# A change to a kernel

A Trainium2 kernel in Tile. Each change is traced through the code before it is run; then its result is given, and at the end why.

## The inputs

The reference program's inputs, by name, type and shape:

~~~text
x: float32 [16, 128, 32, 32]
L0_conv_w_qkv: float32 [1536, 128]
L0_conv_b_qkv: float32 [1536]
L0_conv_w_out: float32 [128, 512]
L0_conv_b_out: float32 [128]
L1_conv_w1: float32 [128, 128, 3, 3]
L1_conv_w2: float32 [128, 128, 3, 3]
L1_conv_gamma1: float32 [128]
L1_conv_beta1: float32 [128]
L1_conv_gamma2: float32 [128]
L1_conv_beta2: float32 [128]
~~~

## The kernel

This version passes the check below.

~~~python
from contextlib import ExitStack
import concourse.bass as bass
import concourse.tile as tile
from concourse import bass_isa, mybir
from concourse.bass import ts
from concourse.masks import make_identity
from concourse._compat import with_exitstack
F32 = mybir.dt.float32
BF16 = mybir.dt.bfloat16
AF = mybir.ActivationFunctionType
ALU = mybir.AluOpType
AX = mybir.AxisListType
PSUM = bass.MemoryType.PSUM
NH = 4
A_LEVELS = 15.0
W_LEVELS = 7.0
BN_EPS = 1e-5
ALPHA_EPS = 1e-12
MAGIC = 12582912.0
@with_exitstack
def attention_then_quantized_convs(
    ctx: ExitStack,
    tc: tile.TileContext,
    x: bass.AP,
    wqkv: bass.AP,
    bqkv: bass.AP,
    woT: bass.AP,
    bo: bass.AP,
    cw1: bass.AP,
    cw2: bass.AP,
    bnp: bass.AP,
    out: bass.AP,
):
    nc = tc.nc
    B, C, N = x.shape
    P = 128
    assert C == P
    HALF = 512
    NHF = N // HALF
    NCH = N // P
    NPR = NCH // 2
    QCH = HALF // P
    VW = 132
    W = 32
    H = N // W
    NTAP = 9
    RPH = HALF // W
    RSPLIT = RPH + 1
    qscale = float(C) ** -0.5
    const = ctx.enter_context(tc.tile_pool(name="const", bufs=1))
    xres = ctx.enter_context(tc.tile_pool(name="xres", bufs=1))
    A_sb = const.tile([P, NH, P], F32, name="A_sb")
    M_sb = const.tile([P, NH, P], F32, name="M_sb")
    u_sb = const.tile([P, NH], F32, name="u_sb")
    bo2 = const.tile([P, 1], F32, name="bo2")
    bnp_sb = const.tile([P, 4], F32, name="bnp_sb")
    wq = [const.tile([P, NTAP, P], BF16, name=f"wq{n}") for n in range(2)]
    s2 = [const.tile([P, 1], F32, name=f"s2_{n}") for n in range(2)]
    sg = [const.tile([P, 1], F32, name=f"sg{n}") for n in range(2)]
    be = [const.tile([P, 1], F32, name=f"be{n}") for n in range(2)]
    zeros = const.tile([P, P], BF16, name="zeros")
    nc.vector.memset(zeros, 0.0)
    vaug = [const.tile([P, NCH, VW], F32, name=f"vaug{i}") for i in range(2)]
    for t in vaug:
        nc.gpsimd.memset(t[:, :, P : P + 1], 1.0)
    ident = const.tile([P, P], F32, name="ident")
    make_identity(nc, ident)
    NDIR = 2
    NWIN = B - NDIR
    def new_pad(pool, i):
        t = pool.tile([P, H + 2, W + 2], BF16, name=f"pad{i}")
        nc.gpsimd.memset(t, 0.0)
        return t
    pads = [new_pad(const, i) for i in range(NDIR)]
    TH, TW = H // 2, W // 2
    NT = TH * TW
    EVEN = TW + 1
    wpad = const.tile([P, H + 2, W + 4], BF16, name="wpad")
    nc.gpsimd.memset(wpad, 0.0)
    U = const.tile([P, 4, 4, P], BF16, name="U")
    stats = [
        const.tile([P, B * NHF - 1, nc.vector.BN_STATS_DIM], F32, name=f"stats{n}")
        for n in range(2)
    ]
    RFIRST = 8
    LROWS = 4
    few = [const.tile([P, 15], F32, name=f"few{n}") for n in range(2)]
    xt = [xres.tile([P, N], F32, name=f"x{b}") for b in range(B)]
    dram = ctx.enter_context(tc.tile_pool(name="dram", bufs=1, space=bass.MemoryType.DRAM))
    y_dram = [dram.tile([P, N], F32, name=f"y_dram{b}") for b in range(NWIN)]
    sp = ctx.enter_context(tc.tile_pool(name="s", bufs=3))
    ps_s = ctx.enter_context(tc.tile_pool(name="ps_s", bufs=2, space=PSUM))
    ps_o = ctx.enter_context(tc.tile_pool(name="ps_o", bufs=2, space=PSUM))
    ps_m = ctx.enter_context(tc.tile_pool(name="ps_m", bufs=2, space=PSUM))
    def keep_busy(n, what):
        ps = ps_m.tile([P, QCH, P], F32, tag="mm", name=f"psz_{what}")
        for _ in range(n):
            nc.tensor.matmul(ps, lhsT=zeros, rhs=zeros.unsqueeze(1).broadcast_to([P, QCH, P]), start=True, stop=True)
    def quantize(pool, pad, src, scale, bias, r0=0, rows=H, tag="qt"):
        t = pool.tile([P, rows * W], F32, tag=tag, name="qt")
        nc.scalar.activation(t, src[:, r0 * W : (r0 + rows) * W], AF.Relu, bias=bias, scale=scale)
        nc.vector.tensor_scalar(t, t, A_LEVELS, MAGIC, ALU.min, ALU.add)
        nc.vector.tensor_scalar(
            pad[:, 1 + r0 : 1 + r0 + rows, 1 : W + 1],
            t.rearrange("p (h w) -> p h w", w=W),
            MAGIC,
            None,
            ALU.subtract,
        )
    def conv(pos, n, pad, y, halves=range(NHF)):
        last = B * NHF - 1
        for k in (pos * NHF + hf for hf in halves):
            top = k % NHF * RPH
            groups = [(0, RPH - LROWS, last), (RPH - LROWS, RPH, last + 1)]
            if k < last:
                groups = [(0, RPH, k)]
            for lo, hi, g in groups:
                pool, tag = ((ps_s, "s"), (ps_m, "mm"), (ps_o, "o"))[g % 3]
                ps = pool.tile([P, (hi - lo) * W], F32, tag=tag, name=f"psc{n}_{g}")
                mid = RFIRST if n == 1 and k == 0 else hi
                for r0, r1 in ((lo, mid), (mid, hi)):
                    for tap in range(NTAP if r0 < r1 else 0):
                        dy, dx = divmod(tap, 3)
                        nc.tensor.matmul(
                            ps[:, (r0 - lo) * W : (r1 - lo) * W].rearrange("p (h w) -> p h w", w=W),
                            lhsT=wq[n][:, tap, :],
                            rhs=pad[:, top + dy + r0 : top + dy + r1, dx : dx + W],
                            start=(tap == 0),
                            stop=(tap == NTAP - 1),
                        )
                i = 3 + 6 * (g - last)
                nc.vector.bn_stats(stats[n][:, g, :] if g < last else few[n][:, i : i + 6], ps)
                nc.scalar.copy(y[:, (top + lo) * W : (top + hi) * W], ps)
    in_order = ctx.enter_context(ExitStack())
    in_order.enter_context(tc.manual_schedule(engines={mybir.EngineType.PE}))
    with ExitStack() as ph:
        pool = lambda name, bufs, **kw: ph.enter_context(tc.tile_pool(name=name, bufs=bufs, **kw))
        qp = pool("q", 4)
        mp = pool("m", 2)
        accp = pool("acc", 3)
        smp = pool("small", 4)
        wp = pool("wprep", 1)
        win = pool("win", 1)
        w_sb = sp.tile([P, NCH, HALF], F32, tag="s", name="w_sb").rearrange("p k n -> p (k n)")
        wqkv_sb = w_sb[:, 0 : NH * 3 * P].rearrange("p (h w i) -> p h w i", h=NH, w=3)
        wo_sb = w_sb[:, NH * 3 * P : NH * 4 * P].rearrange("p (h o) -> p h o", h=NH)
        bqkv_sb = wp.tile([P, NH, 3], F32, name="bqkv_sb")
        bo_sb = wp.tile([P, 1], F32, name="bo_sb")
        raws = [win.tile([P, NTAP, P], F32, tag=t, name=f"raw{t}") for t in ("T", "V")]
        nc.sync.dma_start(out=wqkv_sb[:, 0, 0:2, :], in_=wqkv[:, 0, 0:2, :])
        nc.scalar.dma_start(out=bqkv_sb, in_=bqkv)
        for f in range(NHF):
            nc.sync.dma_start(out=xt[0][:, ts(f, HALF)], in_=x[0][:, ts(f, HALF)])
        nc.scalar.dma_start(out=wqkv_sb[:, 0, 2, :], in_=wqkv[:, 0, 2, :])
        nc.scalar.dma_start(out=wo_sb, in_=woT)
        nc.scalar.dma_start(out=wqkv_sb[:, 1:NH], in_=wqkv[:, 1:NH])
        nc.scalar.dma_start(out=bo_sb, in_=bo)
        nc.scalar.dma_start(out=bnp_sb, in_=bnp)
        for b in range(1, B):
            nc.sync.dma_start(out=xt[b], in_=x[b])
            if b < 3:
                cw = (cw1, cw2)[b - 1]
                nc.sync.dma_start(out=raws[b - 1], in_=cw)
        def behind(f):
            return lambda *a, **kw: tc.keep_in_program_order(f(*a, **kw))
        vtt, vts = behind(nc.vector.tensor_tensor), behind(nc.vector.tensor_scalar)
        vbn, sact, scp = (
            behind(f) for f in (nc.vector.bn_stats, nc.scalar.activation, nc.scalar.copy)
        )
        def fold_qk(h):
            ps = ps_m.tile([P, P + 1], F32, tag="mm", name=f"psA{h}")
            wk = wqkv_sb[:, h, 1, :]
            nc.tensor.matmul(ps[:, 0:P], lhsT=wqkv_sb[:, h, 0, :], rhs=wk, start=True, stop=True)
            nc.tensor.matmul(
                ps[:, P : P + 1], lhsT=wk, rhs=bqkv_sb[:, h, 0:1], start=True, stop=True
            )
            nc.vector.tensor_copy(A_sb[:, h, :], ps[:, 0:P])
            nc.vector.tensor_copy(u_sb[:, h : h + 1], ps[:, P : P + 1])
        def fold_vo(h):
            ps = ps_m.tile([P, P], F32, tag="mm", name=f"psM{h}")
            nc.tensor.matmul(
                ps, lhsT=wqkv_sb[:, h, 2, :], rhs=wo_sb[:, h, :], start=True, stop=True
            )
            nc.scalar.copy(M_sb[:, h, :], ps)
        def fold_bias():
            ps = ps_m.tile([P, 1], F32, tag="mm", name="psb")
            for h in range(NH):
                nc.tensor.matmul(
                    ps,
                    lhsT=wo_sb[:, h, :],
                    rhs=bqkv_sb[:, h, 2:3],
                    start=(h == 0),
                    stop=(h == NH - 1),
                )
            nc.vector.tensor_tensor(bo2, ps, bo_sb, ALU.add)
        def conv_weights(n, mult, wscale):
            raw = raws[n].rearrange("p t o -> p (t o)")
            pmax = wp.tile([P, 1], F32, name=f"pmax{n}")
            tc.keep_in_program_order(
                nc.vector.tensor_reduce(pmax, raw, AX.X, ALU.max, apply_absolute_value=True)
            )
            alpha = wp.tile([P, 1], F32, name=f"alpha{n}")
            nc.gpsimd.partition_all_reduce(alpha, pmax, P, bass_isa.ReduceOp.max)
            nc.vector.tensor_scalar(alpha, alpha, ALPHA_EPS, None, ALU.add)
            ralpha = wp.tile([P, 1], F32, name=f"ralpha{n}")
            nc.vector.reciprocal(ralpha, alpha)
            nc.vector.tensor_scalar(raw, raw, ralpha, 1.0, ALU.mult, ALU.min)
            nc.vector.tensor_scalar(raw, raw, -1.0, W_LEVELS, ALU.max, ALU.mult)
            nc.vector.tensor_scalar(raw, raw, MAGIC, None, ALU.add)
            nc.vector.tensor_scalar(
                wq[n].rearrange("p t o -> p (t o)"), raw, MAGIC, wscale, ALU.subtract, ALU.mult
            )
            s = wp.tile([P, 1], F32, name=f"s{n}")
            nc.vector.tensor_scalar(
                s, alpha, 1.0 / (A_LEVELS * W_LEVELS * wscale), None, ALU.mult
            )
            nc.vector.tensor_tensor(s2[n], s, s, ALU.mult)
            nc.vector.tensor_scalar(
                sg[n], bnp_sb[:, 2 * n : 2 * n + 1], s, mult, ALU.mult, ALU.mult
            )
            nc.vector.tensor_scalar(
                be[n], bnp_sb[:, 2 * n + 1 : 2 * n + 2], mult, None, ALU.mult
            )
        def winograd_weights():
            w = wq[0].rearrange("p (dy dx) o -> p dy dx o", dx=3)
            r = win.tile([P, 4, 3, P], F32, tag="T", name="wrow")
            t = win.tile([P, 4, P], F32, tag="cd", name="wsum")
            tt, tsc = nc.vector.tensor_tensor, nc.vector.tensor_scalar
            vtt(t[:, 0:3], w[:, 0], w[:, 2], ALU.add)
            tt(r[:, 1], t[:, 0:3], w[:, 1], ALU.add)
            tt(r[:, 2], t[:, 0:3], w[:, 1], ALU.subtract)
            tsc(r[:, 0], w[:, 0], 2.0, None, ALU.mult)
            tsc(r[:, 3], w[:, 2], -2.0, None, ALU.mult)
            rf = r.rearrange("p i dx o -> p (i dx) o")
            tsc(rf, rf, 0.25, None, ALU.mult)
            tt(t, r[:, :, 0], r[:, :, 2], ALU.add)
            tt(U[:, :, 1], t, r[:, :, 1], ALU.add)
            tt(U[:, :, 2], t, r[:, :, 1], ALU.subtract)
            tsc(U[:, :, 0], r[:, :, 0], 2.0, None, ALU.mult)
            tsc(U[:, :, 3], r[:, :, 2], -2.0, None, ALU.mult)
        wino = {}
        def win_quantize(b):
            t = win.tile([P, N], F32, tag="cd", name=f"wqt{b}")
            sact(t, xt[b], AF.Relu, scale=A_LEVELS)
            vts(t, t, A_LEVELS, MAGIC, ALU.min, ALU.add)
            dst = wpad[:, 1 : H + 1, :].rearrange("p h (e k) -> p h k e", e=2)[:, :, 0:TW, :]
            vts(
                dst, t.rearrange("p (h k e) -> p h k e", k=TW, e=2), MAGIC, None, ALU.subtract
            )
        def win_rows(b, i):
            if i == 0:
                wino["R"] = win.tile([P, 4, TH, 2 * EVEN], BF16, tag="R", name=f"R{b}")
            d = wpad[:, :, 0 : 2 * EVEN].rearrange("p (h e) c -> p e h c", e=2)
            d0, d1, d2, d3 = d[:, 0, 0:TH], d[:, 1, 0:TH], d[:, 0, 1:], d[:, 1, 1:]
            in0, in1, op = (
                (d0, d2, ALU.subtract), (d1, d2, ALU.add), (d2, d1, ALU.subtract), (d1, d3, ALU.subtract),
            )[i]
            vtt(wino["R"][:, i], in0, in1, op)
        def win_columns(b, j):
            if j == 0:
                wino["V"] = win.tile([P, 4, 4 * TH, TW], BF16, tag="V", name=f"V{b}")
            r = wino["R"].rearrange("p i h c -> p (i h) c")
            d1, d3 = r[:, :, 0:TW], r[:, :, 1 : TW + 1]
            d0, d2 = r[:, :, EVEN : EVEN + TW], r[:, :, EVEN + 1 : EVEN + 1 + TW]
            in0, in1, op = (
                (d0, d2, ALU.subtract), (d1, d2, ALU.add), (d2, d1, ALU.subtract), (d1, d3, ALU.subtract),
            )[j]
            vtt(wino["V"][:, j], in0, in1, op)
        WORDER = (1, 2, 0, 3)
        def win_products(b, g):
            jj, second = divmod(g, 2)
            if g == 0:
                wino["T"] = win.tile([P, 4, 2, NT], F32, tag="T", name=f"T{b}")
            j = WORDER[jj]
            ps = ps_m.tile([P, 2, NT], F32, tag="mm", name=f"psw_{b}_{g}")
            for k, i in enumerate((0, 3) if second else (1, 2)):
                nc.tensor.matmul(
                    ps[:, k, :],
                    lhsT=U[:, i, j, :],
                    rhs=wino["V"][:, j, ts(i, TH), :],
                    start=True,
                    stop=True,
                )
            T = wino["T"][:, jj]
            if second:
                vtt(T, ps, T, ALU.add)
            else:
                m1 = win.tile([P, NT], F32, tag="m1", name=f"wm1_{b}_{g}")
                scp(m1, ps[:, 0, :])
                vtt(T[:, 0], ps[:, 1, :], m1, ALU.add)
                vtt(T[:, 1], m1, ps[:, 1, :], ALU.subtract)
        def win_inverse(b, step):
            T = wino["T"]
            if step == 0:
                wino["cd"] = win.tile([P, 2, 2, NT], F32, tag="cd", name=f"wcd{b}")
                wino["y"] = win.tile([P, N], F32, tag="y", name=f"wy{b}")
            cd, y = wino["cd"], wino["y"]
            if step < 2:
                op = (ALU.add, ALU.subtract)[step]
                vtt(cd[:, step], T[:, 0], T[:, 1], op)
            elif step < 4:
                e = step - 2
                vtt(
                    y.rearrange("p (h a w e) -> p e a h w", a=2, w=TW, e=2)[:, e],
                    cd[:, e].rearrange("p a (h w) -> p a h w", w=TW),
                    T[:, 2 + e].rearrange("p a (h w) -> p a h w", w=TW),
                    ALU.add,
                )
            else:
                for hf in range(NHF):
                    vbn(stats[0][:, b * NHF + hf, :], y[:, ts(hf, HALF)])
                nc.sync.dma_start(out=y_dram[b], in_=y)
        def win_step(u, j):
            b, r = divmod(u - PER - LAG, PER)
            if not 0 <= b < NWIN:
                return
            if r == 0 and j == 3:
                win_quantize(b)
            elif r == 1:
                win_rows(b, j)
            elif r == 2:
                win_columns(b, j)
            elif 3 <= r < 7 and j % 2 == 1:
                win_products(b, 2 * (r - 3) + j // 2)
            elif r == 7:
                win_inverse(b, j)
                if j == 3:
                    win_inverse(b, 4)
        units = [(b, h, f) for b in range(B) for h in range(NH) for f in range(NHF)]
        st, mall, qt, acc = {}, {}, {}, {}
        def project_q(b, h, f):
            ps = ps_m.tile([P, HALF], F32, tag="mm", name=f"psq_{b}_{h}_{f}")
            nc.tensor.matmul(
                ps, lhsT=A_sb[:, h, :], rhs=xt[b][:, ts(f, HALF)], start=True, stop=True
            )
            q = qp.tile([P, HALF], F32, tag="q", name=f"q_{b}_{h}_{f}")
            nc.vector.tensor_scalar(q, ps, u_sb[:, h : h + 1], qscale, ALU.add, ALU.mult)
            qt[b, h, f] = q
        def project_v(b, h, f):
            ps = ps_m.tile([P, QCH, P], F32, tag="mm", name=f"psv_{b}_{h}_{f}")
            for i in range(QCH):
                nc.tensor.matmul(
                    ps[:, i, :],
                    lhsT=xt[b][:, ts(QCH * f + i, P)],
                    rhs=M_sb[:, h, :],
                    start=True,
                    stop=True,
                )
            nc.scalar.copy(vaug[h % 2][:, QCH * f : QCH * (f + 1), 0:P], ps)
        run = {}
        def scores(u, j):
            b, h, f = units[u]
            if j == 0:
                st[u] = sp.tile([P, NCH, HALF], F32, tag="s", name=f"s_{u}")
            ps = ps_s.tile([P, 2, HALF], F32, tag="s", name=f"pss_{u}_{j}")
            for i in range(2):
                nc.tensor.matmul(
                    ps[:, i, :],
                    lhsT=xt[b][:, ts(2 * j + i, P)],
                    rhs=qt[b, h, f],
                    start=True,
                    stop=True,
                )
            nc.scalar.copy(st[u][:, 2 * j : 2 * j + 2, :], ps)
            if j == 1:
                run[u] = mp.tile([P, 2, HALF], F32, tag="run", name=f"run_{u}")
                nc.vector.tensor_tensor(run[u], ps, st[u][:, 0:2, :], ALU.max)
            elif j > 1:
                nc.vector.tensor_tensor(run[u], ps, run[u], ALU.max)
            if j == NPR - 1:
                r = run.pop(u)
                m1 = mp.tile([P, HALF], F32, tag="m1", name=f"m1_{u}")
                nc.vector.tensor_tensor(m1, r[:, 0, :], r[:, 1, :], ALU.max)
                mall[u] = mp.tile([P, HALF], F32, tag="mall", name=f"mall_{u}")
                nc.gpsimd.partition_all_reduce(mall[u], m1, P, bass_isa.ReduceOp.max)
        def shift(u, j):
            t = st[u][:, 2 * j : 2 * j + 2, :]
            m = mall[u].unsqueeze(1).broadcast_to([P, 2, HALF])
            op = vtt if u < LAG else nc.vector.tensor_tensor
            if u == 0 and j == NPR - 1:
                op = nc.gpsimd.tensor_tensor
            op(t, t, m, ALU.subtract)
        def exponentials(u, j0, n):
            t = st[u][:, 2 * j0 : 2 * (j0 + n), :]
            nc.scalar.activation(t, t, AF.Exp)
        pso = {}
        def attend(u, i):
            b, h, f = units[u]
            if i % 2 == 0:
                pso[u] = ps_o.tile([P, 2, VW], F32, tag="o", name=f"pso_{u}_{i}")
            ps = pso[u]
            for k in range(NCH):
                nc.tensor.matmul(
                    ps[:, i % 2, 0 : P + 1],
                    lhsT=st[u][:, k, ts(i, P)],
                    rhs=vaug[h % 2][:, k, 0 : P + 1],
                    start=(k == 0),
                    stop=(k == NCH - 1),
                )
            if h == 0 and i == 0:
                acc[b, f] = accp.tile([P, QCH, P], F32, tag="acc", name=f"acc_{b}_{f}")
            if i % 2 == 1:
                rinv = smp.tile([P, 2], F32, tag="rinv", name=f"rinv_{u}_{i}")
                nc.vector.reciprocal(rinv, ps[:, :, P])
                for k in range(2):
                    a = acc[b, f][:, i - 1 + k, :]
                    if h == 0:
                        nc.vector.tensor_scalar(
                            a, ps[:, k, 0:P], rinv[:, k : k + 1], None, ALU.mult
                        )
                    else:
                        nc.vector.scalar_tensor_tensor(
                            a, ps[:, k, 0:P], rinv[:, k : k + 1], a, ALU.mult, ALU.add
                        )
        def residual(b, f, i0=0, num=QCH):
            a = acc[b, f]
            ps = ps_m.tile([P, num * P], F32, tag="mm", name=f"psr_{b}_{f}_{i0}")
            for i in range(num):
                nc.tensor.transpose(ps[:, ts(i, P)], a[:, i0 + i, :], ident)
            dst = xt[b][:, f * HALF + i0 * P : f * HALF + (i0 + num) * P]
            nc.vector.scalar_tensor_tensor(dst, ps, bo2, dst, ALU.add, ALU.add)
        n = len(units)
        LAG = 2
        PER = NH * NHF
        keep_busy(5, "start")
        fold_qk(0)
        keep_busy(2, "fold")
        for f in range(NHF):
            project_q(0, 0, f)
        for u in range(n + LAG):
            for j in range(NPR):
                if u < n:
                    scores(u, j)
                if u == 0:
                    if j == 0:
                        fold_vo(0)
                        fold_qk(1)
                    else:
                        fold_vo(j)
                        if j + 1 < NH:
                            fold_qk(j + 1)
                        else:
                            fold_bias()
                if 0 <= u - 1 < n and j in (1, 2):
                    per = 1 if u in (1, n) else 2
                    for k in range(2 * j - 2, 2 * j, per):
                        for i in range(k, k + per):
                            shift(u - 1, i)
                        exponentials(u - 1, k, per)
                if u < n and j == 0 and u + NHF < n:
                    project_q(*units[u + NHF])
                if u < n and j == 2 and u not in (2, 3):
                    project_v(*units[u])
                    if u == 1:
                        project_v(*units[2])
                        project_v(*units[3])
                if u == n + 1 and j == 0:
                    conv(B - 2, 0, pads[NDIR - 2], ydir[:, NDIR - 2, :], (0,))
                if u >= LAG:
                    attend(u - LAG, j)
                    pb, ph_, pf = units[u - LAG]
                    if j == 1 and pf == 0 and ph_ == 0 and pb > 0:
                        residual(pb - 1, 1)
                    if j == 1 and pf == 1 and ph_ == NH - 1:
                        residual(pb, 0)
                        if pb == B - 1:
                            residual(pb, 1, 0, QCH // 2)
                win_step(u, j)
            if u in (8, 10):
                conv_weights(u // 2 - 4, (A_LEVELS, 1.0)[u // 2 - 4], (4.0, 1.0)[u // 2 - 4])
            if u == 9:
                winograd_weights()
            b, r = divmod(u - PER - LAG, PER)
            if NWIN <= b < B and r == 2:
                quantize(win, pads[b - NWIN], xt[b], A_LEVELS, 0.0, tag="y")
            if u == n:
                ydir = sp.tile([P, NDIR, N], F32, tag="s", name="ydir")
                dummy = const.tile([P, 1], F32, name="dummy")
                nc.scalar.activation(dummy, st[n - 1][:, NCH - 1, 0:1], AF.Sqrt)
            if u >= LAG:
                st.pop(u - LAG)
        last, pad = B - 1, pads[NDIR - 1]
        quantize(win, pad, xt[last], A_LEVELS, 0.0, 0, RSPLIT, tag="y")
        residual(last, 1, QCH // 2, QCH // 2)
        conv(last - 1, 0, pads[NDIR - 2], ydir[:, NDIR - 2, :], (1,))
        quantize(win, pad, xt[last], A_LEVELS, 0.0, RSPLIT, H - RSPLIT, tag="cd")
        conv(last, 0, pad, ydir[:, NDIR - 1, :])
    yp = ctx.enter_context(tc.tile_pool(name="y", bufs=1))
    tp = ctx.enter_context(tc.tile_pool(name="tmp", bufs=3))
    NPAD = 6
    pads += [new_pad(yp, i) for i in range(len(pads), NPAD)]
    NGR = B * NHF
    def bn_params(n):
        new = lambda what, k=1: const.tile([P, k], F32, name=f"{what}{n}")
        part, mv = new("part", 2), new("mv", 2)
        count = float((NGR - 1) * HALF)
        nc.vector.memset(few[n][:, 0:1], count)
        nc.vector.bn_aggr(part, stats[n].rearrange("p g s -> p (g s)"))
        nc.vector.tensor_copy(few[n][:, 1:2], part[:, 0:1])
        nc.vector.tensor_scalar(few[n][:, 2:3], part[:, 1:2], count, None, ALU.mult)
        nc.vector.bn_aggr(mv, few[n])
        mean, var = mv[:, 0:1], mv[:, 1:2]
        v, rt, r, t, rs, scale, ns, bias = (
            new(x) for x in ("v", "rt", "r", "t", "rs", "scale", "ns", "bias")
        )
        nc.vector.tensor_scalar(v, var, s2[n], BN_EPS, ALU.mult, ALU.add)
        nc.scalar.activation(rt, v, AF.Sqrt)
        nc.vector.reciprocal(r, rt)
        nc.vector.tensor_scalar(t, r, r, v, ALU.mult, ALU.mult)
        nc.vector.tensor_scalar(rs, r, sg[n], None, ALU.mult)
        nc.vector.tensor_scalar(t, t, -0.5, 1.5, ALU.mult, ALU.add)
        nc.vector.tensor_scalar(ns, t, rs, -1.0, ALU.mult, ALU.mult)
        nc.vector.tensor_scalar(scale, t, rs, None, ALU.mult)
        nc.vector.tensor_scalar(bias, mean, ns, be[n], ALU.mult, ALU.add)
        return scale, bias
    ys = {NWIN + i: ydir[:, i, :] for i in range(NDIR)}
    for b0 in range(0, NWIN, 4):
        k = min(4, NWIN - b0)
        if b0 < 8:
            t = sp.tile([P, k, N], F32, tag="s", name=f"yback{b0}")
        else:
            t = yp.tile([P, k, N], F32, name=f"yback{b0}")
        for b in range(b0, b0 + k):
            nc.sync.dma_start(out=t[:, b - b0, :], in_=y_dram[b])
            ys[b] = t[:, b - b0, :]
    keep_busy(12, "norm")
    scale1, bias1 = bn_params(0)
    order = [*range(NWIN, B), *range(NWIN)]
    for i, b in enumerate(order):
        pad = pads[(NDIR + i) % NPAD]
        if i == 0:
            for r0, r1 in ((0, RFIRST + 1), (RFIRST + 1, RSPLIT), (RSPLIT, H)):
                quantize(tp, pad, ys[b], scale1, bias1, r0, r1 - r0)
        else:
            quantize(tp, pad, ys[b], scale1, bias1)
        conv(i, 1, pad, ys[b])
    scale2, bias2 = bn_params(1)
    for i, b in enumerate(order):
        parts = 2 if i == 0 else 1
        for k in range(parts):
            sl = ts(k, N // parts)
            t = ys[b][:, sl]
            nc.scalar.activation(t, t, AF.Identity, bias=bias2, scale=scale2)
            nc.vector.tensor_tensor(t, t, xt[b][:, sl], ALU.add)
            nc.sync.dma_start(out=out[b][:, sl], in_=t)
def kernel(
    x,
    L0_conv_w_qkv,
    L0_conv_b_qkv,
    L0_conv_w_out,
    L0_conv_b_out,
    L1_conv_w1,
    L1_conv_w2,
    L1_conv_gamma1,
    L1_conv_beta1,
    L1_conv_gamma2,
    L1_conv_beta2,
):
    import numpy as np
    import concourse.bacc as bacc
    from concourse.bass_utils import run_bass_kernel_spmd
    x = np.asarray(x)
    b, c, h, w = x.shape
    wqkv = np.asarray(L0_conv_w_qkv).reshape(NH, 3, c, c)
    bqkv = np.asarray(L0_conv_b_qkv).reshape(NH, 3, c)
    wo = np.asarray(L0_conv_w_out).reshape(c, c, NH)
    taps = lambda v: np.asarray(v).reshape(c, c, 9).transpose(1, 2, 0)
    bn = (L1_conv_gamma1, L1_conv_beta1, L1_conv_gamma2, L1_conv_beta2)
    laid = {
        "x": x.reshape(b, c, h * w),
        "wqkv": wqkv.transpose(2, 0, 1, 3),
        "bqkv": bqkv.transpose(2, 0, 1),
        "woT": wo.transpose(1, 2, 0),
        "bo": np.asarray(L0_conv_b_out).reshape(c, 1),
        "cw1": taps(L1_conv_w1),
        "cw2": taps(L1_conv_w2),
        "bnp": np.stack([np.asarray(v) for v in bn], axis=1),
    }
    nc = bacc.Bacc("TRN2", target_bir_lowering=False, num_devices=1)
    arrays, args = {}, []
    for name, a in laid.items():
        a = np.ascontiguousarray(a)
        arrays[f"in_{name}_dram"] = a
        args.append(
            nc.dram_tensor(
                f"in_{name}_dram", a.shape, mybir.dt.from_np(a.dtype), kind="ExternalInput"
            ).ap()
        )
    args.append(nc.dram_tensor("out_0_dram", (b, c, h * w), F32, kind="ExternalOutput").ap())
    with tile.TileContext(nc, schedule_with_timeline_sim=True) as tc:
        attention_then_quantized_convs(tc, *args)
    r = run_bass_kernel_spmd(nc, [arrays], core_ids=[0])
    return r.results[0]["out_0_dram"].reshape(b, c, h, w)
~~~

## The check

Each version is built for the chip and then run in the instruction-level simulator with its race detector on. The run must end, and the outputs must be finite and agree with the reference within bounds. A version can fail by a data race, a semaphore race, a deadlock, NaN or inf, wrong values, a read of memory that it has not written, or a refusal by the build. The simulator fills memory that was never written with NaN and refuses most reads of bytes that still belong to an earlier tile. Tile gives a tile its slot at its first write; tiles of one tag take their slots in the order in which the code first writes them, while other ready work may be reordered; a deadlock over slots is found when the kernel is built. The race detector takes semaphore waits and drains, with what follows from them, as order. Queue order serves between TensorE's matmuls and transposes, except in the row-tile case below; on another engine it does not order a compute instruction's write after an earlier compute instruction's read, whatever the distance. It also counts as data races, when nothing orders them, two engines on one PSUM bank and 32-partition quadrant, reads included; two matmuls from different row tiles of one tiling mode into one bank and quadrant; and two Pool instructions in which different Q7 cores both read or both write the same 16 partitions, the cores being counted from each operand's start partition. A wait on an engine's compute instruction covers its earlier compute instructions. Most reads of SBUF or PSUM bytes last written under another tensor's name are refused, padding included.

## Change 1, to the kernel above

~~~diff
--- before.py
+++ after.py
@@ -422,6 +422,16 @@
         n = len(units)
         LAG = 2
         PER = NH * NHF
+        folds = {
+            (0, 0): [(fold_qk, 1)],
+            (0, 1): [(fold_vo, 0)],
+            (0, 2): [(fold_qk, 2)],
+            (0, 3): [(fold_vo, 1)],
+            (1, 1): [(fold_qk, 3)],
+            (1, 3): [(fold_vo, 2)],
+            (2, 1): [(fold_vo, 3)],
+            (2, 3): [(fold_bias,)],
+        }
         keep_busy(5, "start")
         fold_qk(0)
         keep_busy(2, "fold")
@@ -431,23 +441,15 @@
             for j in range(NPR):
                 if u < n:
                     scores(u, j)
-                if u == 0:
-                    if j == 0:
-                        fold_vo(0)
-                        fold_qk(1)
-                    else:
-                        fold_vo(j)
-                        if j + 1 < NH:
-                            fold_qk(j + 1)
-                        else:
-                            fold_bias()
+                for fold, *head in folds.get((u, j), ()):
+                    fold(*head)
                 if 0 <= u - 1 < n and j in (1, 2):
                     per = 1 if u in (1, n) else 2
                     for k in range(2 * j - 2, 2 * j, per):
                         for i in range(k, k + per):
                             shift(u - 1, i)
                         exponentials(u - 1, k, per)
-                if u < n and j == 0 and u + NHF < n:
+                if j == (1 if u == 0 else 0) and u + NHF < n:
                     project_q(*units[u + NHF])
                 if u < n and j == 2 and u not in (2, 3):
                     project_v(*units[u])
~~~

### Trace

1. The hunks, in order.
 - Hunk 1 adds the dict `folds`, mapping `(u, j)` to fold calls. It touches no buffer itself, but it sets when `wqkv_sb`, `wo_sb`, `A_sb`, `u_sb`, `M_sb`, `bo2` and the `ps_m` tag "mm" are used.
 - Hunk 2a replaces the `if u == 0` block by `for fold, *head in folds.get((u, j), ())`. Folds now run in units 0, 1 and 2.
 - Hunk 2b moves `project_q(*units[u + NHF])` from j = 0 to j = 1 for u = 0, and drops `u < n`. It touches "mm" and the `qp` tag "q".

2. Sizes. The old block calls `fold_vo(j)` for j = 1 to 3 and must cover four heads, so NPR = 4, NCH = 8, N = 1024, NHF = 2. Then H = 32, NT = 256, and a `win_products` tile of 2 x 256 fp32 fills one 2 KiB bank, which agrees. `w_sb` holds 8 x 512 = 4096 fp32 per partition, and the weights use 4 x 4 x 128 = 2048 of them.

3. The dict: are all folds present? `fold_qk` 1, 2, 3 plus the direct `fold_qk(0)`; `fold_vo` 0, 1, 2, 3; `fold_bias` once. `for fold, *head` gives `[1]` for `(fold_qk, 1)` and an empty list for `(fold_bias,)`, so `fold(*head)` has the right arguments. No name is shadowed. Closed.

4. Is `A_sb` written before each `project_q`? At u = 0, j = 1, `units[2]` = (0, 1, 0) reads head 1, folded at (0, 0). At u = 1, j = 0, `units[3]` is head 1 too. At u = 2, j = 0, `units[4]` is head 2, folded at (0, 2). At u = 4, `units[6]` is head 3, folded at (1, 1). `scores(2, 0)` reads `qt[0, 1, 0]`, made at (0, 1). The dropped `u < n` follows from `u + NHF < n`. Every read comes after its writer in program order.

5. Is `M_sb` written before each `project_v`? u = 0, j = 2 reads head 0, folded at (0, 1). u = 1, j = 2 reads head 0 for `units[1]` and head 1 for `units[2]` and `units[3]`; head 1 was folded at (0, 3). u = 4 reads head 2, folded at (1, 3); u = 6 reads head 3, folded at (2, 1). `bo2` from (2, 3) is first read by `residual(0, 0)`, at u = 9 (unit 7, h = 3, f = 1). All of these are satisfied.

6. The weights' lifetime. `w_sb = sp.tile(..., tag="s", name="w_sb")` comes from `sp`, with `bufs=3`. The same tag holds `st[u] = sp.tile([P, NCH, HALF], F32, tag="s", ...)`. Before the change, the last reader of `w_sb` was `fold_bias` at (0, 3). Now `fold_vo(3)` at (2, 1) reads `wqkv_sb[:, 3, 2, :]` and `wo_sb[:, 3, :]`, and `fold_bias` at (2, 3) reads `wo_sb` and not only `bqkv_sb`. A tile is released only once all its accessors are done, so `w_sb` stays live until the matmuls at (2, 3).

7. Slots of tag "s" by first write: `w_sb` (the DMA) slot 0, `st[0]` slot 1 at (0, 0), `st[1]` slot 2 at (1, 0). `st[2]` is first written by `nc.scalar.copy(st[u][:, 2 * j : 2 * j + 2, :], ps)` in `scores(2, 0)`. It needs one of three slots to come free.
 - Slot 0 frees after `fold_bias` at (2, 3).
 - Slot 1 frees after `attend(0, 3)`, issued at u = 2, j = 3, whose matmuls read `st[u][:, k, ts(i, P)]`.
 - Slot 2 frees after `attend(1, 3)`, at u = 3.
 So the copy of `scores(2, 0)` cannot run before PE work of (2, 3) has finished.

8. Can PE reach (2, 3) without that copy? PE is under `tc.manual_schedule(engines={mybir.EngineType.PE})`, inside the stack named `in_order`, so its matmuls keep code order. `scores` takes `ps_s.tile([P, 2, HALF], F32, tag="s", ...)` with `bufs=2`. At u = 2:
 - `scores(2, 0)` takes the slot left by `scores(1, 2)`, whose copy went to `st[1]`; it runs.
 - PE goes on to `project_q(0, 2, 0)` and `attend(0, 0)`.
 - `scores(2, 1)` takes the slot left by `scores(1, 3)`; it runs, as do `fold_vo(3)` and `attend(0, 1)`, as far as this tag is concerned.
 - `scores(2, 2)` needs a third slot. Both are held by the tiles of (2, 0) and (2, 1), each read by a copy into `st[2]`. Neither is released before `st[2]` has a slot.
 - `fold_bias` and `attend(0, 3)` of (2, 3) lie behind `scores(2, 2)` on PE.

9. Is there an escape: could ScalarE reorder, or could the copy be served from elsewhere? Reordering moves other ready work ahead, but the copy itself lacks a slot, whatever else ScalarE does. The `run` max at j = 1 reads `st[u][:, 0:2, :]` and so waits as well. `ps_s` has no other users at that point. The cycle is: `scores(2, 2)` matmul, then the `ps_s` slot, then the copy into `st[2]`, then an `sp` slot, then `fold_bias` or `attend(0, 3)`, then PE order behind `scores(2, 2)`. In the former code slot 0 was free from unit 0, so `st[2]` took it and the cycle did not exist.

10. Remaining place: the "mm" rotation. `fold_qk`, `fold_vo` and `fold_bias` tiles are each evacuated by a VectorE or ScalarE instruction that needs no "s" slot: `A_sb`, `u_sb`, `M_sb` and `bo2` are constants in `const`. The moved `project_q` needs a `qp` slot out of 4, and at (0, 1) only two q tiles precede it. No new fault there. Bank conflicts do not arise, since Tile orders the accesses of a tile and live tiles use separate banks.

11. Weighing. Data dependencies of the moved folds are all met, so wrong values or unwritten reads are not expected. The lifetime of `w_sb` now reaches (2, 3), while `st[2]` needs its slot at (2, 0) with only two score banks pairs to run ahead. This cycle is independent of timing, and slot deadlocks are found when the kernel is built. The forecast is a deadlock.

Verdict before the run: it deadlocks (chance of passing: 3 in 100).

### Result

The version deadlocked.

~~~text
DeadlockException: Deadlock detected!
Tile s_2_327 (needed by I-331, InstTensorCopy from kernel.py::364) is waiting for a slot of tag 's' of pool 's' (bufs=3); all of that tag's slots are held by s_0_213, s_1_264, w_sb_160.
Tile pss_2_2_370 (needed by I-371, InstMatmult from kernel.py::357) is waiting for a slot of tag 's' of pool 'ps_s' (bufs=2); all of that tag's slots are held by pss_2_0_328, pss_2_1_346.
If the tiles on a line above must be live at the same time, raise bufs= for their tag or give some of them another tag.
  line 592, in kernel: with tile.TileContext(nc, schedule_with_timeline_sim=True) as tc:
~~~

## Trying a fix

Steps 7 to 9 found it: `s_2` lacks a slot while `s_0`, `s_1` and `w_sb` hold all three, and `pss_2_2` waits behind `pss_2_0` and `pss_2_1`. The keys `(2, 1)` and `(2, 3)` set it off; the weights' last readers must precede `scores(2, 0)`.

~~~diff
--- before.py
+++ after.py
@@ -429,7 +429,7 @@
             (0, 3): [(fold_vo, 1)],
             (1, 1): [(fold_qk, 3)],
-            (1, 3): [(fold_vo, 2)],
-            (2, 1): [(fold_vo, 3)],
-            (2, 3): [(fold_bias,)],
+            (1, 0): [(fold_vo, 2)],
+            (1, 2): [(fold_vo, 3)],
+            (1, 3): [(fold_bias,)],
         }
         keep_busy(5, "start")
~~~

Every reader of `w_sb` now stands on PE before `scores(2, 0)`, so its slot can pass to `st[2]`; `st[3]` then waits for `attend(0, 3)`, already issued. All eight folds remain, one per step, and precede their consumers. The new risk is closer rotation of the two "mm" slots in unit 1, but each fold is evacuated into a constant and needs no "s" slot. A second hidden fault seems unlikely. Chance of passing: 95 in 100.

The patched version passed the check.

The run confirms that the build finds slots for every tile and that the outputs stay within bounds; the patched version was not run on a chip. The patch cures the fault for the check. It gives up folds in unit 2 and keeps the spread over units 0 and 1. The text before the patch names too much. `fold_vo(3)` at `(2, 1)` stands on PE before `scores(2, 2)`, so that key alone does not close the cycle; of the two keys only `(2, 3)` does. "Must precede `scores(2, 0)`" is likewise stricter than needed: by the trace's count, it is enough for this cycle that the last readers of `w_sb` precede `scores(2, 2)`, a placement that was not run. Even that is needed only while `w_sb` shares tag "s": a tag of its own, if SBUF has room, would also break the cycle.

## Why change 1 failed

The deciding rule is that a tile takes its slot at its first write and keeps it until its accessors are done. The first half comes from the check's text, the second from Tile's release rule. In the kernel before the change, all folds ended at (0, 3), so the slot of `w_sb` could come free without any work of unit 2.

On a chip. The build stops while the instructions are being ordered, so no program exists and nothing reaches a chip.

On a chip. The build stops while the instructions are being ordered, so no program exists and nothing reaches a chip.

The trace in hindsight. The forecast was right. Steps 7 and 8 decided it, and both hold: the count of "s" slots, and the third `ps_s` tile needed with two slots. Step 2 infers NPR = 4 from the four heads; `attend(u, j)` indexing QCH = 4 chunks by the same j agrees. The data dependencies of steps 4 and 5 never came to a run in the failing version. The patched version passed with the moved `project_q` and with the last three folds in unit 1.

To carry over. When a change moves the last reads of a tile later in program order, count the slots of its tag at each later first write, and check whether an in-order engine reaches those reads without needing that write to be done, be it for its data or for a slot that it frees.
